# Two-layer graph network kernel written in raw engine blocks with hand-counted semaphores: adjacency convolution, then two diffusion steps with nucleus attention

A Trainium2 kernel in raw Bass, reviewed for correctness before it was run.

## The reference

~~~python
import numpy as np
import jax
import jax.numpy as jnp
def _softmax(x, axis=-1):
    return jax.nn.softmax(x, axis=axis)
def _gelu(x):
    return jax.nn.gelu(x, approximate=True)
def _silu(x):
    return jax.nn.silu(x)
def _sigmoid(x):
    return jax.nn.sigmoid(x)
def _layernorm(x, axis=-1, eps=1e-05):
    m = jnp.mean(x, axis=axis, keepdims=True)
    v = jnp.var(x, axis=axis, keepdims=True)
    return (x - m) / jnp.sqrt(v + eps)
def _scatter_add(tgt, idx, src, axis=0):
    return tgt.at[idx].add(src)
def _segment_sum(src, seg, n):
    return jax.ops.segment_sum(src, seg, n)
kernel_name = 'mk_adj_preln_d2_adj_r2_905e27'
def setup_inputs(seed: int=0):
    np.random.seed(seed)
    _w = jnp.asarray
    def _rec_inputs():
        import jax
        import jax.numpy as jnp
        _gk = jax.random.key(seed)
        x = -0.0002928 + 1 * jax.random.normal(jax.random.fold_in(_gk, 1), (3327, 256), jnp.float32)
        _w = (1.0 + jnp.arange(3327, dtype=jnp.float32)) ** (-0.5)
        _w = _w / _w.mean()
        _pij = jnp.clip(0.00240457 * _w[:, None] * _w[None, :], 0.0, 1.0)
        _a = jax.random.uniform(jax.random.fold_in(_gk, 2), (3327, 3327)) < _pij
        _a = jnp.logical_or(_a, jnp.eye(3327, dtype=bool))
        _af = _a.astype(jnp.float32)
        adj = _af
        return (x, adj)
    x, adj = _rec_inputs()
    def _L0_gnn_setup():
        import jax, jax.numpy as jnp
        import numpy as np
        N = 4096
        F_IN = 256
        F_OUT = 256
        DENSITY = 0.01
        key = jax.random.key(seed)
        k_x, k_adj, k_w, k_b = jax.random.split(key, 4)
        input_features = jax.random.normal(k_x, (N, F_IN), dtype=jnp.float32)
        adj = (jax.random.uniform(k_adj, (N, N)) < DENSITY).astype(jnp.float32)
        idx = jnp.arange(N)
        adj = adj.at[idx, idx].set(1.0)
        W = jax.random.normal(k_w, (F_IN, F_OUT), dtype=jnp.float32) / np.sqrt(F_IN)
        b = jax.random.normal(k_b, (F_OUT,), dtype=jnp.float32) * 0.01
        return {'input_features': input_features, 'adj': adj, 'W': W, 'b': b}
    _L0_gnn_all = _L0_gnn_setup()
    _L0_gnn_in = {k: v for k, v in _L0_gnn_all.items() if k in ('W', 'b')}
    del _L0_gnn_all
    def _L1_gnn_setup():
        import jax, jax.numpy as jnp
        import numpy as np
        N, D_IN, D_ATTN, STEPS, P_NUC, TAU = (2048, 256, 64, 2, 0.9, 1.0)
        LN_EPS = 1e-05
        def _xavier(key, shape):
            fan_in, fan_out = (shape[-2], shape[-1])
            lim = np.sqrt(6.0 / (fan_in + fan_out))
            return jax.random.uniform(key, shape, jnp.float32, -lim, lim)
        def _adj_from_feats(Xa, W1, W2, W3):
            Q = Xa @ W1
            K = Xa @ W3
            logits = Q @ W2 @ K.T / TAU
            idx = jnp.argsort(-logits, axis=1)
            vals = jnp.take_along_axis(logits, idx, axis=1)
            csum = jnp.cumsum(jax.nn.softmax(vals, axis=1), axis=1)
            k_i = jnp.sum(csum < P_NUC, axis=1) + 1
            ranks = jnp.arange(logits.shape[1])[None, :]
            keep_sorted = ranks < k_i[:, None]
            inv = jnp.argsort(idx, axis=1)
            keep = jnp.take_along_axis(keep_sorted, inv, axis=1)
            masked = jnp.where(keep, logits, -jnp.inf)
            return jax.nn.softmax(masked, axis=1)
        key = jax.random.key(seed)
        ks = jax.random.split(key, 9)
        return {'X': jax.random.normal(ks[0], (N, D_IN), jnp.float32), 'S': jax.random.uniform(ks[1], (N, N), jnp.float32), 'W1': _xavier(ks[2], (D_IN, D_ATTN)), 'W2': _xavier(ks[3], (D_ATTN, D_ATTN)), 'W3': _xavier(ks[4], (D_IN, D_ATTN)), 'U1': _xavier(ks[5], (STEPS, D_IN, D_IN)), 'U2': _xavier(ks[6], (STEPS, D_IN, D_IN)), 'U3': _xavier(ks[7], (STEPS, D_IN, D_IN)), 'gamma': jnp.ones((D_IN,), jnp.float32), 'beta': jnp.zeros((D_IN,), jnp.float32)}
    _L1_gnn_all = _L1_gnn_setup()
    _L1_gnn_in = {k: v for k, v in _L1_gnn_all.items() if k in ('W1', 'W2', 'W3', 'U1', 'U2', 'U3', 'gamma', 'beta')}
    del _L1_gnn_all
    return {'x': x, 'adj': adj, 'L0_gnn_W': _L0_gnn_in['W'], 'L0_gnn_b': _L0_gnn_in['b'], 'L1_gnn_W1': _L1_gnn_in['W1'], 'L1_gnn_W2': _L1_gnn_in['W2'], 'L1_gnn_W3': _L1_gnn_in['W3'], 'L1_gnn_U1': _L1_gnn_in['U1'], 'L1_gnn_U2': _L1_gnn_in['U2'], 'L1_gnn_U3': _L1_gnn_in['U3'], 'L1_gnn_gamma': _L1_gnn_in['gamma'], 'L1_gnn_beta': _L1_gnn_in['beta']}
def reference(x, adj, L0_gnn_W, L0_gnn_b, L1_gnn_W1, L1_gnn_W2, L1_gnn_W3, L1_gnn_U1, L1_gnn_U2, L1_gnn_U3, L1_gnn_gamma, L1_gnn_beta):
    import jax
    import jax.numpy as jnp
    def _L0_gnn_ref(input_features, adj, W, b):
        import jax, jax.numpy as jnp
        import numpy as np
        N = 4096
        F_IN = 256
        F_OUT = 256
        DENSITY = 0.01
        A = (adj != 0).astype(input_features.dtype)
        hidden = input_features @ W + b
        deg = jnp.sum(A, axis=0)
        return A @ hidden / deg[:, None]
    def _L1_gnn_ref(X, S, W1, W2, W3, U1, U2, U3, gamma, beta):
        import jax, jax.numpy as jnp
        import numpy as np
        N, D_IN, D_ATTN, STEPS, P_NUC, TAU = (2048, 256, 64, 2, 0.9, 1.0)
        LN_EPS = 1e-05
        def _xavier(key, shape):
            fan_in, fan_out = (shape[-2], shape[-1])
            lim = np.sqrt(6.0 / (fan_in + fan_out))
            return jax.random.uniform(key, shape, jnp.float32, -lim, lim)
        def _adj_from_feats(Xa, W1, W2, W3):
            Q = Xa @ W1
            K = Xa @ W3
            logits = Q @ W2 @ K.T / TAU
            idx = jnp.argsort(-logits, axis=1)
            vals = jnp.take_along_axis(logits, idx, axis=1)
            csum = jnp.cumsum(jax.nn.softmax(vals, axis=1), axis=1)
            k_i = jnp.sum(csum < P_NUC, axis=1) + 1
            ranks = jnp.arange(logits.shape[1])[None, :]
            keep_sorted = ranks < k_i[:, None]
            inv = jnp.argsort(idx, axis=1)
            keep = jnp.take_along_axis(keep_sorted, inv, axis=1)
            masked = jnp.where(keep, logits, -jnp.inf)
            return jax.nn.softmax(masked, axis=1)
        n = X.shape[0]
        S = S + jnp.eye(n, dtype=X.dtype)
        Rf = S / jnp.clip(S.sum(axis=1, keepdims=True), 1e-12)
        Rb = S / jnp.clip(S.sum(axis=0), 1e-12)[:, None]
        Xf, Xb, Xa = (X, X, X)
        Z = jnp.zeros_like(X)
        for s in range(STEPS):
            A = _adj_from_feats(Xa, W1, W2, W3)
            Xf = Rf @ Xf
            Xb = Rb @ Xb
            Xa = A @ Xa
            Z = Z + (Xf @ U1[s] + Xb @ U2[s] + Xa @ U3[s])
        Y = X + Z
        mu = Y.mean(axis=-1, keepdims=True)
        var = Y.var(axis=-1, keepdims=True)
        return (Y - mu) / jnp.sqrt(var + LN_EPS) * gamma + beta
    h = jnp.maximum(_layernorm(x, axis=-1), 0.0)
    x = x + _L0_gnn_ref(h, adj, L0_gnn_W, L0_gnn_b)
    h = jnp.maximum(_layernorm(x, axis=-1), 0.0)
    x = x + _L1_gnn_ref(h, adj, L1_gnn_W1, L1_gnn_W2, L1_gnn_W3, L1_gnn_U1, L1_gnn_U2, L1_gnn_U3, L1_gnn_gamma, L1_gnn_beta)
    return x
_drawn_inputs = setup_inputs
def setup_inputs(seed=0):
    import zlib
    import numpy as np
    out = dict(_drawn_inputs(seed))
    spreads = {'L1_gnn_gamma': (1.0, 0.2), 'L1_gnn_beta': (0.0, 0.1)}
    factors = {'L0_gnn_b': 4.81}
    for name, (base, spread) in spreads.items():
        noise = np.random.default_rng([zlib.crc32(name.encode()), seed]).standard_normal(out[name].shape)
        drawn = base * np.exp(spread * noise) if base else spread * noise
        out[name] = jnp.asarray(drawn.astype(out[name].dtype))
    for name, factor in factors.items():
        out[name] = (out[name] * factor).astype(out[name].dtype)
    return out
~~~

## The kernel

A first version; none has passed the check yet.

The kernel computes both pre-norm graph layers on one core. It transposes the adjacency once on the tensor engine, uses it for the first convolution, and stores S transposed to DRAM for the two diffusion steps. Each step bisects a per-row cut on the float bits of the exponentials, finishes the nucleus with an eight-wide maximum, and multiplies the kept probabilities by the features through grouped transposes. Engines run as separate streams over 26 row tiles, paired by semaphores whose starting credits stand for buffers that begin free.

~~~python
import concourse.bass as bass
from concourse import mybir
from contextlib import ExitStack
FP32 = mybir.dt.float32
BF16 = mybir.dt.bfloat16
FP16 = mybir.dt.float16
I32 = mybir.dt.int32
ALU = mybir.AluOpType
ACT = mybir.ActivationFunctionType
AX = mybir.AxisListType
P = 128
N = 3327
D = 256
DA = 64
DC = D // P
NT = (N + P - 1) // P
NP = NT * P
TAIL = N - (NT - 1) * P
EPS = 1e-5
NUCLEUS = 0.9
ONE_BITS = 127 << 23
SPAN_BITS = 16 << 23
ROUNDS = 10
ROUNDS_BEFORE_NEXT = 7
TOP = ONE_BITS + 128
CHUNK = 1024
LOGIT_CHUNKS = [(c, min(CHUNK, NP - c)) for c in range(0, NP, CHUNK)]
NL = len(LOGIT_CHUNKS)
FLIP_ADJ = 8
ADJ_GROUPS = [(k, min(FLIP_ADJ, NT - k)) for k in range(0, NT, FLIP_ADJ)]
NA = len(ADJ_GROUPS)
FLIP_P = 4
P_GROUPS = [(k, min(FLIP_P, NT - k)) for k in range(0, NT, FLIP_P)]
NG = len(P_GROUPS)
def graph_layers(nc, x, adj, w0, b0, w1, w2, w3, u1, u2, u3, gamma, beta, out):
    ctx = ExitStack()
    with ctx:
        def sb(name, shape, dt=FP32):
            return ctx.enter_context(nc.sbuf_tensor(name, shape, dt))
        def sem(name):
            return ctx.enter_context(nc.semaphore(name))
        s_dram = nc.dram_tensor("s_scratch", [NT, P, NP], BF16, kind="Internal").ap()
        x1_dram = nc.dram_tensor("x1_scratch", [P, NT * D], FP32, kind="Internal").ap()
        xa_dram = nc.dram_tensor("xa_scratch", [NT, P, D], FP32, kind="Internal").ap()
        y_dram = nc.dram_tensor("y_scratch", [NT, P, D], FP32, kind="Internal").ap()
        xcur = sb("xcur", [P, NT, D])
        parts = sb("parts", [P, NT, 2, D], FP16)
        both = sb("both", [P, NT, 2, 2 * D], FP16)
        q_t = sb("q_t", [P, NP])
        k_t = sb("k_t", [P, NP])
        y_all = parts[:, :, :, :].rearrange("p t a d -> p (t a d)").bitcast(FP32).rearrange("p (t d) -> p t d", t=NT)
        x1_all = both[:, 0:NT // 2, :, :].rearrange("p t a d -> p (t a d)").bitcast(FP32).rearrange(
            "p (t d) -> p t d", t=NT)
        expo = [sb(f"expo{b}", [P, NP]) for b in range(2)]
        natural = [expo[b][:, 0:NP // 2].bitcast(BF16) for b in range(2)]
        window = sb("window", [P, NP + 8])
        flipped = [sb(f"flipped{b}", [P, FLIP_P * P]) for b in range(2)]
        s_tile = [sb(f"s_tile{b}", [P, NT, P], BF16) for b in range(2)]
        q_tile = sb("q_tile", [P, P])
        ht = [sb(f"ht{b}", [P, D]) for b in range(2)]
        xt = sb("xt", [P, DC, P])
        xfb = sb("xfb", [P, 2 * D])
        xfbt = sb("xfbt", [P, 2 * DC, P])
        y_tile = sb("y_tile", [P, D])
        y_in = sb("y_in", [P, D])
        qraw = sb("qraw", [DA, P])
        w0_sb = flipped[0][:, :].rearrange("p (c n) -> p c n", c=DC)
        b0_sb = y_in
        w1_sb = sb("w1_sb", [P, DC, DA])
        w3_sb = sb("w3_sb", [P, DC, 2, DA])
        w2_sb = sb("w2_sb", [DA, 2, DA])
        u_sb = sb("u_sb", [P, 3, DC, D])
        gamma_sb = u_sb[:, 0, 0, :]
        beta_sb = u_sb[:, 0, 1, :]
        ident = sb("ident", [P, P])
        ident_bf = sb("ident_bf", [P, P], BF16)
        ones_bf = sb("ones_bf", [P, 1], BF16)
        zeros_bf = sb("zeros_bf", [P, P], BF16)
        ones8 = sb("ones8", [P, 8])
        stats6 = sb("stats6", [P, 6])
        stats2 = sb("stats2", [P, 2])
        mean = sb("mean", [P, NT])
        var = sb("var", [P, NT])
        rstd = sb("rstd", [P, NT])
        row_n = sb("row_n", [P, NT])
        col_n = sb("col_n", [P, NT])
        deg_inv = sb("deg_inv", [P, NT])
        row_inv = sb("row_inv", [P, NT])
        col_inv = sb("col_inv", [P, NT])
        maxes = sb("maxes", [P, NL])
        neg_max = [sb(f"neg_max{b}", [P, 1]) for b in range(2)]
        total = [sb(f"total{b}", [P, 1]) for b in range(2)]
        kept_inv = [sb(f"kept_inv{b}", [P, 1]) for b in range(2)]
        target = sb("target", [P, 1])
        mass = sb("mass", [P, 1])
        move = sb("move", [P, 1])
        cut = sb("cut", [P, 1], I32)
        top8 = sb("top8", [P, 8])
        csum = sb("csum", [P, 9])
        keep8 = sb("keep8", [P, 8])
        edge = sb("edge", [P, 7])
        pick = sb("pick", [P, 8])
        least = sb("least", [P, 1])
        top = sb("top", [P, 1])
        kept = sb("kept", [P, 1])
        below = sb("below", [P, 1])
        odd = sb("odd", [P, 32])
        odd_t = sb("odd_t", [P, 32])
        odd_q = sb("odd_q", [P, 1])
        odd4 = sb("odd4", [1, 4])
        odd_n = sb("odd_n", [1, 1], I32)
        bank = [ctx.enter_context(nc.psum_tensor(f"bank{i}", [P, 512], FP32)) for i in range(4)]
        lg = [ctx.enter_context(nc.psum_tensor(f"lg{i}", [P, CHUNK], FP32)) for i in range(2)]
        flip_ps = bank[0:2]
        pv_ps = bank[2]
        s_ps = bank[3]
        sems, credit, unit = {}, {}, {}
        def signal(name, free=0, dma=False):
            sems[name] = sem(name)
            unit[name] = 16 if dma else 1
            credit[name] = free * unit[name]
        def after(eng, name, n):
            eng.wait_ge(sems[name], n * unit[name] + credit[name])
        def done(instruction, name):
            instruction.then_inc(sems[name], unit[name])
        for name in ("x_in", "weights_in", "x1_stored", "xa_in", "x1_in", "out_done"):
            signal(name, dma=True)
        for name in ("x_pad", "consts", "var_ready", "std_ready", "h_ready", "cols_done", "x1_ready",
                     "second_ready", "y_norm", "conv_done", "conv_turned", "conv_turned_out", "proj_done", "s_made",
                     "tile_ready", "first_x", "first_qk_step"):
            signal(name)
        for b in range(2):
            signal(f"nat_in{b}", dma=True)
            signal(f"s_stored{b}", 1, dma=True)
        signal("adj_flipped", 2 * NA)
        signal("adj_moved_v", 1)
        signal("adj_moved_s", 1)
        signal("conv_out", 1)
        signal("proj_out", 1)
        signal("first_turned", 2)
        signal("first_qk_out", 2)
        for s in range(2):
            for name in ("q_ready", "logits", "logits_copied", "expo_ready", "probs_ready", "p_moved", "p_used",
                         "pv_done", "fb_t_ready", "x_turned", "x_t_ready", "qk_step", "qk_out"):
                signal(f"{name}_{s}")
            signal(f"u_in_{s}", dma=True)
            for b in range(2):
                signal(f"s_in{b}_{s}", dma=True)
                signal(f"xa_stored{b}_{s}", 1, dma=True)
            signal(f"y_stored_{s}", 1, dma=True)
            signal(f"y_in_{s}", dma=True)
            for name, free in (("s_done", 2), ("fb_ready", 1), ("fb_turned", 1), ("lo_ready", 1), ("logits_used", 2),
                               ("p_flipped", 1), ("xa_ready", 2), ("y_out", 1), ("y_done", 1)):
                signal(f"{name}_{s}", free)
        V, A, G, T = nc.vector, nc.scalar, nc.gpsimd, nc.tensor
        def tiles_loop(eng, body):
            with eng.Fori(0, NT // 2 - 1) as i:
                for b in range(2):
                    body(i * 2 + b, i, b)
            for b in range(2):
                body(NT - 2 + b, NT // 2 - 1, b)
        def is_last(t):
            return isinstance(t, int) and t == NT - 1
        def tile3(buf, t):
            return buf[:, t, :] if isinstance(t, int) else buf[:, bass.ds(t, 1), :].rearrange("p a d -> p (a d)")
        def tile4(buf, t, part):
            if isinstance(t, int):
                return buf[:, t, part, :]
            return buf[:, bass.ds(t, 1), part:part + 1, :].rearrange("p a q d -> p (a q d)")
        def dram_tile(buf, t):
            return buf[t] if isinstance(t, int) else buf[bass.ds(t, 1)].rearrange("a p n -> (a p) n")
        def flat(ap):
            return ap.rearrange("p a b -> p (a b)")
        block = ctx.enter_context(nc.Block())
        @block.sync
        def _(sp):
            def spread(v):
                return v.rearrange("(a n) -> a n", a=1).broadcast_to([P, D])
            after(sp, "x_pad", 1)
            done(sp.dma_start(xcur[:, 0:NT - 1, :], x[0:(NT - 1) * P, :].rearrange("(t p) d -> p t d", p=P)), "x_in")
            done(sp.dma_start(xcur[0:TAIL, NT - 1, :], x[(NT - 1) * P:N, :]), "x_in")
            done(sp.dma_start(w0_sb[:, :, :], w0.rearrange("(c p) n -> p c n", p=P)), "weights_in")
            done(sp.dma_start(b0_sb[:, :], spread(b0)), "weights_in")
            done(sp.dma_start(w1_sb[:, :, :], w1.rearrange("(c p) n -> p c n", p=P)), "weights_in")
            for j in range(2):
                done(sp.dma_start(w3_sb[:, :, j, :], w3.rearrange("(c p) n -> p c n", p=P)), "weights_in")
                done(sp.dma_start(w2_sb[:, j, :], w2), "weights_in")
            def load_u(s):
                for j, u in enumerate((u1, u2, u3)):
                    done(sp.dma_start(u_sb[:, j, :, :], u[s].rearrange("(c p) n -> p c n", p=P)), f"u_in_{s}")
            load_u(0)
            def store_s(t, m, b):
                after(sp, "s_made", t + 1)
                done(sp.dma_start(dram_tile(s_dram, t), flat(s_tile[b][:, :, :])), f"s_stored{b}")
            tiles_loop(sp, store_s)
            after(sp, "x1_ready", 1)
            done(sp.dma_start(x1_dram, flat(x1_all)), "x1_stored")
            for b in range(2):
                after(sp, f"s_stored{b}", NT // 2)
            for s in range(2):
                def load(t, m, b):
                    after(sp, f"s_done_{s}", t - 1)
                    done(sp.dma_start(flat(s_tile[b][:, :, :]), dram_tile(s_dram, t)), f"s_in{b}_{s}")
                    if s == 1:
                        after(sp, "y_done_1", t)
                        done(sp.dma_start(y_in[:, :], dram_tile(y_dram, t)), "y_in_1")
                tiles_loop(sp, load)
                if s == 0:
                    for b in range(2):
                        after(sp, f"xa_stored{b}_0", NT // 2)
                    after(sp, "y_stored_0", NT)
                    after(sp, "y_done_0", NT)
                    done(sp.dma_start(xcur[:, :, :], xa_dram.rearrange("t p d -> p t d")), "xa_in")
                    load_u(1)
            after(sp, "y_done_1", NT)
            done(sp.dma_start(flat(xcur[:, :, :]), x1_dram), "x1_in")
            done(sp.dma_start(gamma_sb, spread(gamma)), "x1_in")
            done(sp.dma_start(beta_sb, spread(beta)), "x1_in")
            after(sp, "y_norm", 1)
            done(sp.dma_start(out[0:(NT - 1) * P, :].rearrange("(t p) d -> p t d", p=P), xcur[:, 0:NT - 1, :]), "out_done")
            done(sp.dma_start(out[(NT - 1) * P:N, :], xcur[0:TAIL, NT - 1, :]), "out_done")
            after(sp, "out_done", 2)
        @block.gpsimd
        def _(pool):
            for m in (ident, ident_bf):
                G.memset(m[:, :], 0.0)
            pool.drain()
            for m in (ident, ident_bf):
                G.affine_select(out=m[:, :], in_=m[:, :], compare_op=ALU.not_equal, fill=1.0, base=0,
                                pattern=[[-1, P]], channel_multiplier=1)
            G.memset(ones_bf[:, :], 1.0)
            G.memset(zeros_bf[:, :], 0.0)
            G.memset(ones8[:, :], 1.0)
            G.memset(odd[:, :], 0.0)
            for b in range(2):
                G.memset(natural[b][:, N:NP], 0.0)
            G.memset(window[:, N:NP + 8], -1.0)
            pool.drain()
            done(pool.nop(), "consts")
            def load_adj(t, m, b):
                after(pool, "adj_flipped", (t - 1) * NA)
                after(pool, "x_in", 2)
                if is_last(t):
                    G.memset(natural[b][:, :], 0.0)
                    pool.drain()
                    done(pool.dma_start(natural[b][0:TAIL, 0:N], adj[(NT - 1) * P:N, :]), f"nat_in{b}")
                else:
                    done(pool.dma_start(natural[b][:, 0:N], adj[bass.ds(t * P, P), :]), f"nat_in{b}")
            tiles_loop(pool, load_adj)
            after(pool, "x1_stored", 1)
            def low_parts(t, m, b):
                after(pool, "fb_ready_0", t + 1)
                done(G.tensor_tensor(tile4(both, t, 1), xfb[:, :], tile4(both, t, 0), ALU.subtract), "lo_ready_0")
            tiles_loop(pool, low_parts)
        @block.scalar
        def _(act):
            after(act, "var_ready", 1)
            done(A.activation(rstd[:, :], var[:, :], ACT.Sqrt), "std_ready")
            def convolve(t, m, b):
                after(act, f"s_stored{b}", m)
                for g, (k0, n) in enumerate(ADJ_GROUPS):
                    if g % 2:
                        after(act, "adj_flipped", t * NA + g + 1)
                        done(A.activation(flat(s_tile[b][:, k0:k0 + n, :]), flip_ps[1][:, :].bitcast(BF16)[:, 0:n * P],
                                          ACT.Copy), "adj_moved_s")
                after(act, "conv_done", t + 1)
                A.activation(y_tile[:, :], s_ps[:, 0:D], ACT.Copy)
                done(A.activation(row_n[:, bass.ds(t, 1)], s_ps[:, D:D + 1], ACT.Copy), "conv_out")
                after(act, "conv_turned", t + 1)
                done(A.activation(flat(xt[:, :, :]), pv_ps[:, 0:D], ACT.Copy), "conv_turned_out")
            tiles_loop(act, convolve)
            after(act, "var_ready", 2)
            done(A.activation(rstd[:, :], var[:, :], ACT.Sqrt), "std_ready")
            def query_key(t, half, steps, outs):
                r0, r1 = DA * half, DA * (half + 1)
                after(act, steps, t * 2 + 1)
                A.activation(qraw[:, :], flip_ps[0][0:DA, 0:P], ACT.Copy)
                done(A.activation(k_t[r0:r1, bass.ds(t * P, P)], flip_ps[0][r0:r1, P:2 * P], ACT.Copy), outs)
                after(act, steps, t * 2 + 2)
                done(A.activation(q_t[r0:r1, bass.ds(t * P, P)], flip_ps[0][r0:r1, 2 * P:3 * P], ACT.Copy), outs)
            def first_query_key(t, m, b):
                after(act, "first_turned", t + 1)
                done(A.activation(flat(xt[:, :, :]), pv_ps[:, D:2 * D], ACT.Copy), "first_x")
                query_key(t, 0, "first_qk_step", "first_qk_out")
            tiles_loop(act, first_query_key)
            after(act, "second_ready", 1)
            after(act, "x1_stored", 1)
            for s in range(2):
                act.drain()
                r0, r1 = DA * s, DA * (s + 1)
                def stage_query(t):
                    done(A.activation(q_tile[r0:r1, :], q_t[r0:r1, bass.ds(t * P, P)], ACT.Copy), f"q_ready_{s}")
                def exponentials(t, b):
                    after(act, f"logits_copied_{s}", t + 1)
                    done(A.activation(expo[b][:, 0:N], expo[b][:, 0:N], ACT.Exp, bias=neg_max[b][:, :],
                                      accum_out=total[b][:, :]), f"expo_ready_{s}")
                def step(t, m, b):
                    after(act, f"s_done_{s}", t + 1)
                    after(act, f"fb_turned_{s}", t)
                    if s == 0:
                        after(act, "lo_ready_0", t)
                    A.activation(xfb[:, 0:D], s_ps[:, 0:D], ACT.Copy, scale=row_inv[:, bass.ds(t, 1)])
                    last = A.activation(xfb[:, D:2 * D], s_ps[:, 0:D] if s == 0 else s_ps[:, D:2 * D], ACT.Copy,
                                        scale=col_inv[:, bass.ds(t, 1)])
                    if s == 0:
                        act.drain()
                        last = A.activation(tile4(both, t, 0), xfb[:, :], ACT.Copy)
                    done(last, f"fb_ready_{s}")
                    if not is_last(t):
                        after(act, f"logits_{s}", (t + 1) * NL)
                        stage_query(t + 1)
                        exponentials(t + 1, 1 - b)
                    for g, (k0, n) in enumerate(P_GROUPS):
                        after(act, f"p_flipped_{s}", t * NG + g + 1)
                        if g >= 2:
                            after(act, f"p_used_{s}", t * NG + g - 1)
                        done(A.activation(flipped[g % 2][:, 0:n * P], flip_ps[g % 2][:, 0:n * P], ACT.Copy), f"p_moved_{s}")
                    after(act, f"pv_done_{s}", t + 1)
                    if s == 0:
                        after(act, f"xa_stored{b}_0", m)
                    done(A.activation(ht[b][:, :], pv_ps[:, 0:D], ACT.Copy, scale=kept_inv[b][:, :]), f"xa_ready_{s}")
                    after(act, f"fb_turned_{s}", t + 1)
                    done(A.activation(flat(xfbt[:, :, :]), flip_ps[1][:, :], ACT.Copy), f"fb_t_ready_{s}")
                    after(act, f"x_turned_{s}", t + 1)
                    done(A.activation(flat(xt[:, :, :]), pv_ps[:, D:2 * D], ACT.Copy), f"x_t_ready_{s}")
                    if s == 0:
                        query_key(t, 1, "qk_step_0", "qk_out_0")
                        after(act, "xa_ready_0", t + 1)
                        done(act.dma_start(dram_tile(xa_dram, t), ht[b][:, :]), f"xa_stored{b}_0")
                    after(act, f"y_done_{s}", t + 1)
                    if s == 0:
                        after(act, "y_stored_0", t)
                        done(A.activation(y_tile[:, :], pv_ps[:, 0:D], ACT.Copy), "y_out_0")
                        after(act, "y_out_0", t + 1)
                        done(act.dma_start(dram_tile(y_dram, t), y_tile[:, :]), "y_stored_0")
                    else:
                        done(A.activation(tile3(y_all, t), pv_ps[:, 0:D], ACT.Copy), "y_out_1")
                stage_query(0)
                exponentials(0, 0)
                tiles_loop(act, step)
            after(act, "var_ready", 3)
            done(A.activation(rstd[:, :], var[:, :], ACT.Sqrt), "std_ready")
        @block.tensor
        def _(pe):
            after(pe, "consts", 1)
            after(pe, "h_ready", 1)
            after(pe, "weights_in", 7)
            T.matmul(lg[0][:, 0:NT], zeros_bf[:, :], zeros_bf[:, 0:NT], start=True, stop=True)
            def convolve(t, m, b):
                after(pe, f"nat_in{b}", m + 1)
                for k in range(NT):
                    T.matmul(lg[0][:, k:k + 1], natural[b][:, k * P:(k + 1) * P], ones_bf[:, :], start=False, stop=True,
                             skip_group_check=True)
                for g, (k0, n) in enumerate(ADJ_GROUPS):
                    after(pe, "adj_moved_s" if g % 2 else "adj_moved_v", t * (NA // 2) + g // 2)
                    view = flip_ps[g % 2][:, :].bitcast(BF16)
                    for k in range(n):
                        last = T.transpose(view[:, k * P:(k + 1) * P], natural[b][:, (k0 + k) * P:(k0 + k + 1) * P],
                                           ident_bf[:, :])
                    done(last, "adj_flipped")
                after(pe, "adj_moved_v", (t + 1) * (NA // 2))
                after(pe, "adj_moved_s", (t + 1) * (NA // 2))
                after(pe, "conv_out", t)
                for k in range(NT):
                    for part in range(2):
                        T.matmul(s_ps[:, 0:D], s_tile[b][:, k, :], parts[:, k, part, :], start=(k == 0 and part == 0),
                                 stop=(k == NT - 1 and part == 1), skip_group_check=True)
                    last = T.matmul(s_ps[:, D:D + 1], s_tile[b][:, k, :], ones_bf[:, :], start=False, stop=(k == NT - 1),
                                    skip_group_check=True)
                done(last, "conv_done")
                after(pe, "conv_out", t + 1)
                after(pe, "proj_out", t)
                for c in range(DC):
                    last = T.transpose(pv_ps[:, c * P:(c + 1) * P], y_tile[:, c * P:(c + 1) * P], ident[:, :])
                done(last, "conv_turned")
                after(pe, "conv_turned_out", t + 1)
                for c in range(DC):
                    last = T.matmul(pv_ps[:, D:2 * D], xt[:, c, :], w0_sb[:, c, :], start=(c == 0), stop=(c == DC - 1))
                done(last, "proj_done")
            tiles_loop(pe, convolve)
            done(T.matmul(lg[0][:, 0:NT], zeros_bf[:, :], zeros_bf[:, 0:NT], start=False, stop=True, skip_group_check=True),
                 "cols_done")
            def query_key(t, half, steps, outs):
                for c in range(DC):
                    T.matmul(flip_ps[0][0:DA, 0:P], w1_sb[:, c, :], xt[:, c, :], start=(c == 0), stop=(c == DC - 1))
                for c in range(DC):
                    last = T.matmul(flip_ps[0][:, P:2 * P], flat(w3_sb[:, c, :, :]), xt[:, c, :], start=(c == 0),
                                    stop=(c == DC - 1))
                done(last, steps)
                after(pe, outs, t * 2 + 1)
                done(T.matmul(flip_ps[0][:, 2 * P:3 * P], flat(w2_sb[:, :, :]), qraw[:, :], start=True, stop=True), steps)
            def first_query_key(t, m, b):
                after(pe, "tile_ready", t + 1)
                after(pe, "first_qk_out", t * 2)
                for c in range(DC):
                    last = T.transpose(pv_ps[:, D + c * P:D + (c + 1) * P], ht[b][:, c * P:(c + 1) * P], ident[:, :])
                done(last, "first_turned")
                after(pe, "first_x", t + 1)
                query_key(t, 0, "first_qk_step", "first_qk_out")
            tiles_loop(pe, first_query_key)
            after(pe, "first_qk_out", 2 * NT)
            after(pe, "second_ready", 1)
            for s in range(2):
                r0, r1 = DA * s, DA * (s + 1)
                def logits(t):
                    after(pe, f"q_ready_{s}", t + 1)
                    for c, (c0, w) in enumerate(LOGIT_CHUNKS):
                        after(pe, f"logits_used_{s}", t * NL + c - 1)
                        for c1 in range(0, w, 512):
                            n = min(512, w - c1)
                            last = T.matmul(lg[c % 2][:, c1:c1 + n], q_tile[r0:r1, :], k_t[r0:r1, c0 + c1:c0 + c1 + n],
                                            start=True, stop=True)
                        done(last, f"logits_{s}")
                def step(t, m, b):
                    after(pe, f"s_in{b}_{s}", m + 1)
                    after(pe, f"fb_ready_{s}", t)
                    width, src = (D, parts) if s == 0 else (2 * D, both)
                    for k in range(NT):
                        for part in range(2):
                            last = T.matmul(s_ps[:, 0:width], s_tile[b][:, k, :], src[:, k, part, :],
                                            start=(k == 0 and part == 0), stop=(k == NT - 1 and part == 1))
                    done(last, f"s_done_{s}")
                    if not is_last(t):
                        logits(t + 1)
                    after(pe, f"probs_ready_{s}", t + 1)
                    after(pe, f"y_out_{s}", t)
                    def times_rows(g):
                        k0, n = P_GROUPS[g]
                        after(pe, f"p_moved_{s}", t * NG + g + 1)
                        for k in range(n):
                            last = T.matmul(pv_ps[:, 0:D], flipped[g % 2][:, k * P:(k + 1) * P], xcur[:, k0 + k, :],
                                            start=(k0 + k == 0), stop=(k0 + k == NT - 1))
                        done(last, f"pv_done_{s}" if g == NG - 1 else f"p_used_{s}")
                    for g, (k0, n) in enumerate(P_GROUPS):
                        if g >= 2:
                            after(pe, f"p_moved_{s}", t * NG + g - 1)
                        for k in range(n):
                            last = T.transpose(flip_ps[g % 2][:, k * P:(k + 1) * P],
                                               expo[b][:, (k0 + k) * P:(k0 + k + 1) * P], ident[:, :])
                        done(last, f"p_flipped_{s}")
                        if g >= 1:
                            times_rows(g - 1)
                    times_rows(NG - 1)
                    after(pe, f"fb_ready_{s}", t + 1)
                    for c in range(2 * DC):
                        last = T.transpose(flip_ps[1][:, c * P:(c + 1) * P], xfb[:, c * P:(c + 1) * P], ident[:, :])
                    done(last, f"fb_turned_{s}")
                    after(pe, f"xa_ready_{s}", t + 1)
                    for c in range(DC):
                        last = T.transpose(pv_ps[:, D + c * P:D + (c + 1) * P], ht[b][:, c * P:(c + 1) * P], ident[:, :])
                    done(last, f"x_turned_{s}")
                    after(pe, f"fb_t_ready_{s}", t + 1)
                    after(pe, f"x_t_ready_{s}", t + 1)
                    if s == 0:
                        query_key(t, 1, "qk_step_0", "qk_out_0")
                    if s == 0:
                        T.matmul(pv_ps[:, 0:D], ident[:, :], tile3(xcur, t), start=True, stop=False)
                    else:
                        after(pe, "y_in_1", t + 1)
                        T.matmul(pv_ps[:, 0:D], ident[:, :], y_in[:, :], start=True, stop=False)
                    for j, turned in enumerate((xfbt[:, 0:DC, :], xfbt[:, DC:2 * DC, :], xt[:, :, :])):
                        for c in range(DC):
                            last = T.matmul(pv_ps[:, 0:D], turned[:, c, :], u_sb[:, j, c, :], start=False,
                                            stop=(j == 2 and c == DC - 1))
                    done(last, f"y_done_{s}")
                    if s == 0:
                        after(pe, "qk_out_0", (t + 1) * 2)
                if s == 1:
                    after(pe, "xa_in", 1)
                    after(pe, "lo_ready_0", NT)
                after(pe, f"u_in_{s}", 3)
                logits(0)
                tiles_loop(pe, step)
        @block.vector
        def _(dve):
            for name in sems:
                if credit[name]:
                    dve.sem_inc(sems[name], credit[name])
            V.memset(xcur[:, NT - 1, :], 0.0).then_inc(sems["x_pad"], 1)
            after(dve, "x_in", 2)
            def norm_stats(src, t):
                V.bn_stats(stats6[:, :], src)
                dve.drain()
                V.bn_aggr(stats2[:, :], stats6[:, :])
                dve.drain()
                V.tensor_copy(mean[:, bass.ds(t, 1)], stats2[:, 0:1])
                V.tensor_scalar(var[:, bass.ds(t, 1)], stats2[:, 1:2], EPS, None, ALU.add)
                dve.drain()
            def stds(n):
                done(dve.nop(), "var_ready")
                after(dve, "std_ready", n)
                V.reciprocal(rstd[:, :], rstd[:, :])
                dve.drain()
            def normalised(dst, src, t):
                V.tensor_scalar(dst, src, mean[:, bass.ds(t, 1)], rstd[:, bass.ds(t, 1)], ALU.subtract, ALU.mult)
                dve.drain()
            def rectified_parts(t, h):
                V.tensor_scalar(h, h, 0.0, None, ALU.max)
                dve.drain()
                V.tensor_copy(tile4(parts, t, 0), h)
                dve.drain()
                V.tensor_tensor(tile4(parts, t, 1), h, tile4(parts, t, 0), ALU.subtract)
                dve.drain()
            tiles_loop(dve, lambda t, m, b: norm_stats(tile3(xcur, t), t))
            stds(1)
            def first_norm(t, m, b):
                normalised(ht[0][:, :], tile3(xcur, t), t)
                rectified_parts(t, ht[0][:, :])
            tiles_loop(dve, first_norm)
            done(dve.nop(), "h_ready")
            after(dve, "consts", 1)
            after(dve, "weights_in", 7)
            def convolve(t, m, b):
                after(dve, f"s_stored{b}", m)
                for g, (k0, n) in enumerate(ADJ_GROUPS):
                    if g % 2 == 0:
                        after(dve, "adj_flipped", t * NA + g + 1)
                        done(V.tensor_copy(flat(s_tile[b][:, k0:k0 + n, :]), flip_ps[0][:, :].bitcast(BF16)[:, 0:n * P]),
                             "adj_moved_v")
                after(dve, "conv_done", t + 1)
                done(V.tensor_tensor(tile3(s_tile[b], t), tile3(s_tile[b], t), ident_bf[:, :], ALU.add), "s_made")
                after(dve, "proj_done", t + 1)
                done(V.scalar_tensor_tensor(out=tile3(x1_all, t), in0=b0_sb[:, :], scalar=row_n[:, bass.ds(t, 1)],
                                            in1=pv_ps[:, D:2 * D], op0=ALU.mult, op1=ALU.add), "proj_out")
            tiles_loop(dve, convolve)
            after(dve, "cols_done", 1)
            V.tensor_copy(col_n[:, :], lg[0][:, 0:NT])
            dve.drain()
            V.tensor_copy(deg_inv[:, :], col_n[:, :])
            dve.drain()
            V.tensor_tensor(deg_inv[:, NT - 1:NT], deg_inv[:, NT - 1:NT], ident[:, P - 1:P], ALU.add)
            dve.drain()
            V.reciprocal(deg_inv[:, :], deg_inv[:, :])
            for sums, inverse in ((row_n, row_inv), (col_n, col_inv)):
                V.tensor_scalar(inverse[:, :], sums[:, :], 1.0, 1e-12, ALU.add, ALU.max)
                dve.drain()
                V.reciprocal(inverse[:, :], inverse[:, :])
            dve.drain()
            def second_stats(t, m, b):
                V.scalar_tensor_tensor(out=tile3(x1_all, t), in0=tile3(x1_all, t), scalar=deg_inv[:, bass.ds(t, 1)],
                                       in1=tile3(xcur, t), op0=ALU.mult, op1=ALU.add)
                dve.drain()
                norm_stats(tile3(x1_all, t), t)
            tiles_loop(dve, second_stats)
            done(dve.nop(), "x1_ready")
            stds(2)
            def second_norm(t, m, b):
                after(dve, "first_turned", t - 1)
                normalised(ht[b][:, :], tile3(x1_all, t), t)
                rectified_parts(t, ht[b][:, :])
                done(V.tensor_copy(tile3(xcur, t), ht[b][:, :]), "tile_ready")
            tiles_loop(dve, second_norm)
            dve.drain()
            done(dve.nop(), "second_ready")
            for s in range(2):
                def copy_logits(t, b):
                    if not (isinstance(t, int) and t == 0):
                        after(dve, f"p_flipped_{s}", (t - 1) * NG)
                    for c, (c0, w) in enumerate(LOGIT_CHUNKS):
                        w = min(w, N - c0)
                        after(dve, f"logits_{s}", t * NL + c + 1)
                        done(V.tensor_scalar(expo[b][:, c0:c0 + w], lg[c % 2][:, 0:w], 1.0, None, ALU.mult, ALU.max,
                                             accum_out=maxes[:, c:c + 1]), f"logits_used_{s}")
                    dve.drain()
                    V.tensor_reduce(out=top[:, :], in_=maxes[:, :], axis=AX.X, op=ALU.max)
                    dve.drain()
                    done(V.tensor_scalar(neg_max[b][:, :], top[:, :], -1.0, None, ALU.mult), f"logits_copied_{s}")
                def bisect(b, r):
                    width = SPAN_BITS >> (r + 1)
                    V.scalar_tensor_tensor(out=window[:, 0:N], in0=expo[b][:, 0:N], scalar=cut[:, :].bitcast(FP32),
                                           in1=expo[b][:, 0:N], op0=ALU.is_ge, op1=ALU.mult, accum_out=mass[:, :])
                    dve.drain()
                    V.tensor_scalar(move[:, :], mass[:, :], target[:, :], float(width), ALU.is_ge, ALU.mult)
                    dve.drain()
                    V.scalar_tensor_tensor(out=cut[:, :], in0=move[:, :], scalar=0.0 if r == ROUNDS - 1 else -width / 2.0,
                                           in1=cut[:, :], op0=ALU.add, op1=ALU.add)
                    dve.drain()
                def count_odd(flags):
                    V.tensor_copy(odd[:, 0:1], flags)
                    dve.drain()
                    V.transpose(odd_t[:, :], odd[:, :])
                    dve.drain()
                    V.tensor_reduce(out=odd_q[:, :], in_=odd_t[:, :], axis=AX.X, op=ALU.max)
                    dve.drain()
                    for q in range(4):
                        V.tensor_copy(odd4[0:1, q:q + 1], odd_q[32 * q:32 * q + 1, :])
                    dve.drain()
                    V.tensor_reduce(out=odd_n[:, :], in_=odd4[:, :], axis=AX.X, op=ALU.max)
                    dve.drain()
                def keep_flags():
                    V.tensor_tensor_scan(csum[:, 1:9], ones8[:, :], top8[:, :], mass[:, :], ALU.mult, ALU.add)
                    V.tensor_copy(csum[:, 0:1], mass[:, :])
                    dve.drain()
                    V.tensor_scalar(keep8[:, :], csum[:, 0:8], target[:, :], None, ALU.is_lt)
                    dve.drain()
                def step(t, m, b):
                    after(dve, f"expo_ready_{s}", t + 1)
                    V.tensor_scalar(target[:, :], total[b][:, :], NUCLEUS, None, ALU.mult)
                    V.memset(cut[:, :], TOP - SPAN_BITS // 2)
                    dve.drain()
                    for r in range(ROUNDS):
                        if r == ROUNDS_BEFORE_NEXT and not is_last(t):
                            copy_logits(t + 1, 1 - b)
                        bisect(b, r)
                    V.scalar_tensor_tensor(out=window[:, 0:N], in0=expo[b][:, 0:N], scalar=cut[:, :].bitcast(FP32),
                                           in1=expo[b][:, 0:N], op0=ALU.is_lt, op1=ALU.mult, accum_out=mass[:, :])
                    dve.drain()
                    V.max(out=top8[:, :], in_=window[:, 0:N])
                    V.scalar_tensor_tensor(out=mass[:, :], in0=mass[:, :], scalar=-1.0, in1=total[b][:, :], op0=ALU.mult,
                                           op1=ALU.add)
                    dve.drain()
                    keep_flags()
                    V.tensor_tensor(edge[:, :], keep8[:, 0:7], keep8[:, 1:8], ALU.subtract)
                    dve.drain()
                    V.scalar_tensor_tensor(out=pick[:, 0:7], in0=edge[:, :], scalar=1.0, in1=top8[:, 0:7], op0=ALU.mult,
                                           op1=ALU.mult, accum_out=least[:, :])
                    dve.drain()
                    V.scalar_tensor_tensor(out=pick[:, 0:7], in0=edge[:, :], scalar=1.0, in1=top8[:, 1:8], op0=ALU.mult,
                                           op1=ALU.mult, accum_out=below[:, :])
                    dve.drain()
                    V.tensor_tensor(pick[:, 0:1], least[:, :], below[:, :], ALU.is_le)
                    dve.drain()
                    count_odd(pick[:, 0:1])
                    left = dve.alloc_register(nc.get_next_instruction_name() + "_left")
                    dve.reg_load(left, odd_n[0:1, 0:1])
                    with dve.If(dve.snap(left) < 1):
                        V.scalar_tensor_tensor(out=expo[b][:, 0:N], in0=expo[b][:, 0:N], scalar=least[:, :],
                                               in1=expo[b][:, 0:N], op0=ALU.is_ge, op1=ALU.mult, accum_out=kept[:, :])
                        dve.drain()
                    with dve.Else():
                        with dve.While(dve.snap(left) > 0):
                            V.tensor_tensor(pick[:, :], top8[:, :], keep8[:, :], ALU.mult)
                            dve.drain()
                            V.tensor_reduce(out=least[:, :], in_=pick[:, :], axis=AX.X, op=ALU.add)
                            dve.drain()
                            V.scalar_tensor_tensor(out=pick[:, :], in0=keep8[:, :], scalar=-1.0, in1=pick[:, :],
                                                   op0=ALU.add, op1=ALU.add)
                            V.tensor_tensor(mass[:, :], mass[:, :], least[:, :], ALU.add)
                            dve.drain()
                            V.match_replace(out=window[:, :], in_to_replace=pick[:, :], in_values=window[:, :],
                                            imm_value=-1.0)
                            dve.drain()
                            V.max(out=top8[:, :], in_=window[:, 0:N])
                            V.tensor_tensor(below[:, :], mass[:, :], target[:, :], ALU.is_lt)
                            dve.drain()
                            keep_flags()
                            count_odd(below[:, :])
                            dve.reg_load(left, odd_n[0:1, 0:1])
                        V.scalar_tensor_tensor(out=expo[b][:, 0:N], in0=window[:, 0:N], scalar=0.0, in1=expo[b][:, 0:N],
                                               op0=ALU.max, op1=ALU.subtract, accum_out=kept[:, :])
                        dve.drain()
                    dve.end_ifs()
                    after(dve, f"xa_ready_{s}", t - 1)
                    done(V.reciprocal(kept_inv[b][:, :], kept[:, :]), f"probs_ready_{s}")
                    dve.drain()
                if s == 1:
                    after(dve, "p_flipped_0", NT * NG)
                for b in range(2):
                    V.memset(expo[b][:, N:NP], 0.0)
                dve.drain()
                copy_logits(0, 0)
                tiles_loop(dve, step)
            after(dve, "y_out_1", NT)
            tiles_loop(dve, lambda t, m, b: norm_stats(tile3(y_all, t), t))
            stds(3)
            after(dve, "x1_in", 3)
            def last_norm(t, m, b):
                normalised(ht[b][:, :], tile3(y_all, t), t)
                V.tensor_tensor(ht[b][:, :], ht[b][:, :], gamma_sb, ALU.mult)
                dve.drain()
                V.tensor_tensor(ht[b][:, :], ht[b][:, :], beta_sb, ALU.add)
                dve.drain()
                V.tensor_tensor(tile3(xcur, t), tile3(xcur, t), ht[b][:, :], ALU.add)
                dve.drain()
            tiles_loop(dve, last_norm)
            done(dve.nop(), "y_norm")
_INS = ["x", "adj", "L0_gnn_W", "L0_gnn_b", "L1_gnn_W1", "L1_gnn_W2", "L1_gnn_W3", "L1_gnn_U1", "L1_gnn_U2",
        "L1_gnn_U3", "L1_gnn_gamma", "L1_gnn_beta"]
def kernel(**inputs):
    import numpy as np
    import concourse.bacc as bacc
    from concourse.bass_utils import run_bass_kernel_spmd
    nc = bacc.Bacc("TRN2", target_bir_lowering=False, num_devices=1)
    arrays, args = {}, []
    for name in _INS:
        a = np.ascontiguousarray(inputs[name])
        arrays[f"in_{name}"] = a
        args.append(nc.dram_tensor(f"in_{name}", a.shape, mybir.dt.from_np(a.dtype), kind="ExternalInput").ap())
    args.append(nc.dram_tensor("result", (N, D), FP32, kind="ExternalOutput").ap())
    graph_layers(nc, *args)
    r = run_bass_kernel_spmd(nc, [arrays], core_ids=[0])
    return r.results[0]["result"]
~~~

## The check

The check is the build for the chip, then a run in the instruction-level simulator with its race detector on. The run must end, and the outputs must be finite and agree with the reference within bounds. The ways it can end:

A. it passes
B. a data race: two accesses to the same memory (SBUF, PSUM or DRAM) that nothing orders, a PSUM bank conflict among them
C. a semaphore race: a wait that different increments can meet, or an increment or clear that is not ordered with a wait and can change what the wait sees
D. deadlock or hang: instructions wait on each other for ever, whether the build finds the cycle, the simulator stops, or the run times out
E. NaN or inf turns up in an output or on the way
F. wrong values: finite, but they differ from the reference by more than the check allows
G. a read of memory that was never written or still holds another tile's data, or an access out of bounds
H. the build refuses the kernel: no space, an operand or instruction that the hardware rules do not allow, or a check of the builder such as low-precision accumulation
I. the chip stops the program with an error

## The review, before the run

Constants: NT = 26, NP = 3328, TAIL = 127, NA = 4, NL = 4, and NG = 7 (six groups of four blocks and one of two).

**Space.** The SBUF tensors sum to about 212.1 kB per partition with each rounded to 32 bytes. The Trainium skill's SBUF page leaves about 208 KiB (212,992 bytes), so it fits, tightly. PSUM is four single banks plus two double ones, exactly eight. The 92 semaphores fit.

**Convolution phase.**
- `natural[b]` is reloaded after `adj_flipped` reaches `(t - 1) * NA` plus credit 8, so tile t-2 has been flipped.
- `flip_ps` alternates DVE and ACT; `t * (NA // 2) + g // 2` plus credit 1 matches two moves per tile on each.
- `s_tile[b]` is rewritten only after `s_stored{b}` reaches m, and the diagonal add waits for `conv_done`.
- In `s_ps`, only the first matmul starts the group. Column D then finds its bit clear and overwrites before accumulating.
- Padded row 3327 stays zero; `deg_inv` gets 1 from `ident[:, P - 1:P]`.

**Aliases.** `x1_all` lies over `both`, and ACT waits for `x1_stored` before writing it. `y_all` lies over `parts`, last read in step 0. `w0_sb` over `flipped[0]` and `b0_sb` over `y_in` are dead before reuse.

**Credits.** DVE adds every credit before `h_ready`, `s_made` or any later signal lets another engine increment those semaphores. No wait can be met by two unordered increments.

**Logits.** Chunk c waits for `t * NL + c - 1` plus credit 2, which is the use two chunks earlier on the same `lg` buffer. `copy_logits` waits for the previous user of `expo[b]`. Dependent DVE operations have drains between them.

**Nucleus.** Cut values are multiples of 64 below 2^30, so fp32 arithmetic on the bits is exact. The final cut is an upper bound with mass below target. Padded row 3327 ties everywhere in step 0 and sends tile 25 into the `While`. Whether `dve.snap(left) > 0` is re-evaluated each trip cannot be settled from the page, but that is late in step 0.

**Grouped P·X product, the least trusted place.** PE ends each group with `done(last, f"pv_done_{s}" if g == NG - 1 else f"p_used_{s}")`. So `p_used` rises six times per tile; the seventh group raises `pv_done`. ACT waits `after(act, f"p_used_{s}", t * NG + g - 1)`, which assumes seven per tile. `p_used` has no credit.

The tile base is therefore t too high, and ACT needs t + g - 1 uses inside the current tile:
- Tile 0, g = 2: needs 1, from `times_rows(0)`. Correct.
- Tile 1, g = 2: needs 8 = 6 + 2. PE flips group 2 and then runs `times_rows(1)`, which needs only moves 0 and 1. This passes one group later than necessary. Group 6 needs 12 = 6 + 6 and also passes.
- Tile 2, g = 2: needs 15. Tiles 0 and 1 gave 12, and `times_rows(0)` and `times_rows(1)` bring it to 14. The fifteenth increment is `times_rows(2)`.

`times_rows(2)` first executes `after(pe, f"p_moved_{s}", t * NG + g + 1)`, which is 17. Sixteen moves exist, and the seventeenth is the very ACT copy waiting for `p_used` 15. PE can flip group 3 first because that needs only move 16, but then it stops too. No other engine increments either semaphore.

ACT and PE therefore block each other in step 0 at tile 2, and DVE and SP stop behind `xa_ready` and `s_done`. The error makes the wait too strict, so it creates no race on `flipped` beforehand. The other waits in tiles 0 and 1 (`fb_ready`, `lo_ready_0`, `xa_ready`, `qk_out_0`, `y_out_0`) have matching counts.

What could precede it is a build refusal, such as the tight SBUF or the bf16 by fp16 matmul, or a race in the earlier phases. None was found.

A 2%, B 3%, C 1%, D 86%, E 1%, F 1%, G 1%, H 5%, I 0%.

Forecast: D

## The result

The version deadlocked.

~~~text
DeadlockException: Deadlock detected!
simulate(): machine quiescent with 30 timeline(s) still parked — deadlock:
  core 0 I-1865: parked on DeviceAcquire { device: Engine { engine: PE, component: WAIT_STAGE }, role: OTHER, parts: DeviceParts { mask: 65535, mode: 0 } }
  core 0 I-1865: parked on SemWait { wait: SyncWait { sync_type: semaphore, id: 139, ant_name: Some("p_moved_0"), wait_mode: sem_ge_reg, wait_value: None, wait_reg: Some("PE_tmp_1862") }, receive_overhead_ns: 29 }
  core 0 I-1866: parked on DeviceAcquire { device: Engine { engine: PE, component: WAIT_STAGE }, role: OTHER, parts: DeviceParts { mask: 65535, mode: 0 } }
  core 0 I-1867: parked on DeviceAcquire { device: Engine { engine: PE, component: WAIT_STAGE }, role: OTHER, parts: DeviceParts { mask: 65535, mode: 0 } }
  core 0 I-1868: parked on DeviceAcquire { device: Engine { engine: PE, component: WAIT_STAGE }, role: OTHER, parts: DeviceParts { mask: 65535, mode: 0 } }
  core 0 I-1870: parked on DeviceAcquire { device: Engine { engine: PE, component: WAIT_STAGE }, role: OTHER, parts: DeviceParts { mask: 65535, mode: 0 } }
  core 0 I-1871: parked on DeviceAcquire { device: Engine { engine: PE, component: WAIT_STAGE }, role: OTHER, parts: DeviceParts { mask: 65535, mode: 0 } }
  core 0 I-1872: parked on DeviceAcquire { device: Engine { engine: PE, component: WAIT_STAGE }, role: OTHER, parts: DeviceParts { mask: 65535, mode: 0 } }
  core 0 I-1873: parked on DeviceAcquire { device: Engine { engine: PE, component: WAIT_STAGE }, role: OTHER, parts: DeviceParts { mask: 65535, mode: 0 } }
  core 0 I-5148: parked on SemWait { wait: SyncWait { sync_type: semaphore, id: 154, ant_name: Some("s_done_0"), wait_mode: sem_ge_reg, wait_value: None, wait_reg: Some("SP_tmp_113") }, receive_overhead_ns: 0 }
  core 0 I-5160: parked on SemWait { wait: SyncWait { sync_type: semaphore, id: 155, ant_name: Some("fb_ready_0"), wait_mode: sem_ge_reg, wait_value: None, wait_reg: Some("Pool_tmp_279") }, receive_overhead_ns: 8 }
  core 0 I-519: parked on SemWait { wait: SyncWait { sync_type: semaphore, id: 140, ant_name: Some("p_used_0"), wait_mode: sem_ge_reg, wait_value: None, wait_reg: Some("Activation_tmp_516") }, receive_overhead_ns: 8 }
  core 0 I-521: parked on DeviceAcquire { device: Engine { engine: Activation, component: WAIT_STAGE }, role: OTHER, parts: DeviceParts { mask: 65535, mode: 0 } }
  core 0 I-5248: parked on SemWait { wait: SyncWait { sync_type: semaphore, id: 159, ant_name: Some("p_flipped_0"), wait_mode: sem_ge_reg, wait_value: None, wait_reg: Some("DVE_tmp_3867") }, receive_overhead_ns: 11 }
[cut]
~~~

## The repair

A later version passed the same check. Against the failing version:

~~~diff
--- before.py
+++ after.py
@@ -101,6 +101,7 @@
         edge = sb("edge", [P, 7])
         pick = sb("pick", [P, 8])
         least = sb("least", [P, 1])
+        real_row = sb("real_row", [P, 1])
         top = sb("top", [P, 1])
         kept = sb("kept", [P, 1])
         below = sb("below", [P, 1])
@@ -313,7 +314,7 @@
                     for g, (k0, n) in enumerate(P_GROUPS):
                         after(act, f"p_flipped_{s}", t * NG + g + 1)
                         if g >= 2:
-                            after(act, f"p_used_{s}", t * NG + g - 1)
+                            after(act, f"p_used_{s}", t * (NG - 1) + g - 1)
                         done(A.activation(flipped[g % 2][:, 0:n * P], flip_ps[g % 2][:, 0:n * P], ACT.Copy), f"p_moved_{s}")
                     after(act, f"pv_done_{s}", t + 1)
                     if s == 0:
@@ -536,6 +537,8 @@
                 dve.drain()
                 V.reciprocal(inverse[:, :], inverse[:, :])
             dve.drain()
+            V.tensor_scalar(real_row[:, :], ident[:, P - 1:P], -1.0, 1.0, ALU.mult, ALU.add)
+            dve.drain()
             def second_stats(t, m, b):
                 V.scalar_tensor_tensor(out=tile3(x1_all, t), in0=tile3(x1_all, t), scalar=deg_inv[:, bass.ds(t, 1)],
                                        in1=tile3(xcur, t), op0=ALU.mult, op1=ALU.add)
@@ -575,7 +578,10 @@
                     V.scalar_tensor_tensor(out=cut[:, :], in0=move[:, :], scalar=0.0 if r == ROUNDS - 1 else -width / 2.0,
                                            in1=cut[:, :], op0=ALU.add, op1=ALU.add)
                     dve.drain()
-                def count_odd(flags):
+                def find_odd(flags, t):
+                    if is_last(t):
+                        V.tensor_tensor(flags, flags, real_row[:, :], ALU.mult)
+                        dve.drain()
                     V.tensor_copy(odd[:, 0:1], flags)
                     dve.drain()
                     V.transpose(odd_t[:, :], odd[:, :])
@@ -620,7 +626,7 @@
                     dve.drain()
                     V.tensor_tensor(pick[:, 0:1], least[:, :], below[:, :], ALU.is_le)
                     dve.drain()
-                    count_odd(pick[:, 0:1])
+                    find_odd(pick[:, 0:1], t)
                     left = dve.alloc_register(nc.get_next_instruction_name() + "_left")
                     dve.reg_load(left, odd_n[0:1, 0:1])
                     with dve.If(dve.snap(left) < 1):
@@ -628,7 +634,7 @@
                                                in1=expo[b][:, 0:N], op0=ALU.is_ge, op1=ALU.mult, accum_out=kept[:, :])
                         dve.drain()
                     with dve.Else():
-                        with dve.While(dve.snap(left) > 0):
+                        with dve.While(left):
                             V.tensor_tensor(pick[:, :], top8[:, :], keep8[:, :], ALU.mult)
                             dve.drain()
                             V.tensor_reduce(out=least[:, :], in_=pick[:, :], axis=AX.X, op=ALU.add)
@@ -644,7 +650,7 @@
                             V.tensor_tensor(below[:, :], mass[:, :], target[:, :], ALU.is_lt)
                             dve.drain()
                             keep_flags()
-                            count_odd(below[:, :])
+                            find_odd(below[:, :], t)
                             dve.reg_load(left, odd_n[0:1, 0:1])
                         V.scalar_tensor_tensor(out=expo[b][:, 0:N], in0=window[:, 0:N], scalar=0.0, in1=expo[b][:, 0:N],
                                                op0=ALU.max, op1=ALU.subtract, accum_out=kept[:, :])
~~~

## Which parts matter

Each of these was run through the same check:

- only the part of the repair at lines 104 to 104 (from `top = sb("top", [P, 1])`) of the failing version: deadlocked, as before
- the repair without its part at lines 316 to 316 (from `after(act, f"p_used_{s}", t * NG + g - 1)`) of the failing version: deadlocked, as before
- the repair without its part at lines 539 to 539 (from `def second_stats(t, m, b):`) of the failing version: read memory that it had not written, or went out of bounds ("RuntimeError: Attempt to read data for sbuf tensor real_row (id: 63) accessed memory that's uninitialized")

## Why

**The fault.** PE and ACT disagree about how many times `p_used` rises in a tile. PE closes each group with `done(last, f"pv_done_{s}" if g == NG - 1 else f"p_used_{s}")`. With NG = 7, six groups raise `p_used` and the last raises `pv_done`. ACT waits with `after(act, f"p_used_{s}", t * NG + g - 1)`, which counts seven per tile, and `p_used` has no starting credit. The threshold is therefore t too high.

**Why two tiles pass.**
- Tile 0 has no excess.
- In tile 1, group 2 needs 8. Tile 0 gave 6, and `times_rows(0)` and `times_rows(1)` bring the count to 8.
- Those two calls need only moves 0 and 1, which ACT makes without waiting on `p_used`. The excess of one delays ACT but does not stop it.

**Why tile 2 stops.** In ACT's code order, the wait at group 2 needs 2 * 7 + 1 = 15. Only after it comes the copy that would be the seventeenth `p_moved` increment.

In PE's code order, tiles 0 and 1 gave 12, and `times_rows(0)` and `times_rows(1)` bring the count to 14. PE then flips group 3, which needs 16 moves, and all 16 exist. Next it calls `times_rows(2)`, whose first instruction is the wait for 17 moves. The matmuls that would be the fifteenth `p_used` increment stand after that wait. ACT waits for PE's fifteenth use, PE waits for ACT's seventeenth move, and no other engine raises either semaphore.

**The tool's message.** It shows PE parked on `p_moved_0` and ACT parked on `p_used_0`. The other semaphore waits shown follow by the same count, with credits included:
- DVE has finished tile 2. In tile 3, `copy_logits(t + 1, 1 - b)` asks `p_flipped_0` for 21 + 1, while PE has raised it to 18 + 1.
- SP's load of tile 5 needs `s_done_0` at 4 + 2, and it stands at 3 + 2.
- GpSimd's `low_parts` for tile 3 needs `fb_ready_0` at 4 + 1, and it stands at 3 + 1.

The part of the message shown prints no semaphore values, so these numbers come from the code.

**The repair.** The line that removes the deadlock is `after(act, f"p_used_{s}", t * (NG - 1) + g - 1)`. At tile 2, group 2 it needs 13, which `times_rows(0)` supplies. For any g the threshold is exactly the end of `times_rows(g - 2)`, the last reader of `flipped[g % 2]`. Groups 0 and 1 are covered by the previous tile's `pv_done` wait. The change is a cure, since the buffer stays protected. It holds for both steps, because `s` is in the name.

The runs agree. The repair without this line still deadlocked, and declaring `real_row` alone changed nothing.

**The rest of the repair.** The `real_row` lines and `with dve.While(left):` have no part in this deadlock. DVE was parked in tile 3 on a semaphore, not in the `While`.

Leaving out the lines that fill `real_row` gave an uninitialised read, because the repaired `find_odd` reads it. That is a dependency inside the repair. It also shows that DVE reached tile 25, the only tile where `is_last(t)` lets `real_row` be read.

**Not settled.** No run has the `p_used` line alone. Padded row 3327 has all logits equal in step 0, so `keep8` has no edge and the failing version would enter the `While` at tile 25. Whether `dve.While(dve.snap(left) > 0)` then ends is not run. The repaired loop without the `real_row` masking is not run either.

## On a chip

The same hang is to be expected on a chip: both thresholds and both increment counts are fixed by the code, so ACT and PE would wait for each other at any timing. The Trainium skill's page "Debugging Trainium Hangs" lists an unsatisfiable set of semaphore waits first among kernel-level causes of a hang. No chip run is shown.

## The review in hindsight

The forecast was right. The deciding step was counting that "`p_used` rises six times per tile" against a wait built on NG = 7, and then carrying the count to tile 2 instead of stopping at tile 0 or 1, where the wait still passes. Putting PE's `p_moved` wait of 17 next to ACT's `p_used` wait of 15 closed the cycle.

One detail was wrong: "DVE and SP stop behind `xa_ready` and `s_done`". SP does stop on `s_done_0`, but the tool shows DVE on `p_flipped_0`. At tile 2 the wait `after(dve, f"xa_ready_{s}", t - 1)` needs 1 plus credit 2, and two tiles have already brought it to 2 plus credit 2. DVE therefore passes into tile 3 and stops in `copy_logits`. The letter does not depend on this.

The doubt about `dve.snap(left) > 0` was left open as lying later in step 0. The repair does rewrite that line, but no run tests it separately.

## What to carry to other kernels

When a loop's last trip signals a different semaphore, count the increments per outer trip of each semaphore separately, and use that count, not the loop length, in every wait on it. A base that is one too high per tile can pass for several tiles on the slack of a double buffer, so carry the count forward until the excess exceeds the slack. Here tiles 0 and 1 passed and tile 2 stopped. After a deadlock, look for a cycle of engines in which each one's wait stands in front of the increment that the next one needs; here it was two engines, and the other parked engines shown followed from them.
